# A change to a kernel

A Trainium2 kernel in raw Bass. Each change is traced through the code before it is run; then its result is given, and at the end why.

## The inputs

From the reference program:

~~~python
kernel_name = 'mk_flamingo_gated_d1_seqx_r4_893e5c'
~~~

The reference program's inputs, by name, type and shape:

~~~text
x: float32 [4, 512, 512]
itok_BxS_13_99985: int32 [4, 512]
ctx_2048: float32 [4, 512, 512]
g_xattn: float32 [1]
g_ffn: float32 [1]
L0_ffn_gate_W: float32 [6, 512]
L0_ffn_W1: float32 [6, 512, 352]
L0_ffn_b1: float32 [6, 352]
L0_ffn_W2: float32 [6, 352, 512]
L0_ffn_b2: float32 [6, 512]
~~~

## The kernel

This version passes the check below. Parts that the changes do not touch are left out, as marked.

~~~python
from contextlib import ExitStack
import math
import concourse.bass as bass
from concourse import mybir
FP32 = mybir.dt.float32
FP32R = mybir.dt.float32r
BF16 = mybir.dt.bfloat16
FP16 = mybir.dt.float16
I32 = mybir.dt.int32
U32 = mybir.dt.uint32
ALU = mybir.AluOpType
ACT = mybir.ActivationFunctionType
AX_X = mybir.AxisListType.X
P = 128
EPS = 1e-5
VOCAB = 25000
def at_least(engine, sem, value):
    if not (isinstance(value, int) and value <= 0):
        engine.wait_ge(sem, value)
def wait_apart(engine, sem, value, counted):
    engine.wait_ge(sem, value)
    if not isinstance(value, int):
        engine.sem_inc(counted, 1)
class Chain:
    def __init__(self, engine, sem, counted):
        self.engine, self.sem, self.counted, self.at = engine, sem, counted, 0
    def sign(self, ins):
        self.at = self.at + 1
        ins.then_inc(self.sem, 1)
        return self.at
    def wait(self, count, apart=False):
        if apart:
            wait_apart(self.engine, self.sem, count, self.counted)
        else:
            self.engine.wait_ge(self.sem, count)
    def run(self, ins, apart=False):
        self.wait(self.sign(ins), apart)
def flamingo_kernel(nc, x, ids, ctx, g_xattn, g_ffn, gate_w, w1, b1, w2, b2, out):
    B, S, D = x.shape
    E = ctx.shape[0]
    F1 = ctx.shape[1]
    NE, _, F2 = w1.shape
    N = B * S
    KD = D // P
    DS = D + 2
    KF1 = F1 // P
    IDC = N // P
    FIRST_BY_POOL = 3
    LATER_BY_POOL = 3 * IDC // 4
    TILES = N // P + E - 1
    RING = 6
    LOOPED = (TILES - RING + 1) // RING * RING
    AHEAD = 4
    TT = S // P
    EARLY = TT + E - 1
    PREP = TILES - 7
    LATER = TILES - E
    BY_ACT = (1, 2, 5, 6)
    BY_DVE = tuple(n for n in range(E * KD) if n not in BY_ACT)
    FC = -(-F2 // P)
    FM = [min(P, F2 - c * P) for c in range(FC)]
    BIAS_ROW = FM[-1]
    REST = (FC - 1) * P
    W1N = KD * P + KD * REST
    WN = W1N + FC * D
    PARTS = [slice(0, KD * P), slice(KD * P, W1N), slice(W1N, WN)]
    EXPERT_IDS = VOCAB // E
    assert N <= 2048 and AHEAD == E and E + 1 == RING - 1
    assert EARLY < RING + 2 and TILES - 7 > EARLY + 2 and F1 == D and BIAS_ROW % 32 == 0 and FM[-1] < P and B >= 2
    x_rows = x.rearrange("b s d -> (b s) d")
    x1_rows = nc.dram_tensor("x1_scratch", [N + TILES * P, DS], FP32, kind="Internal").ap()
    with ExitStack() as stack:
        def sb(name, shape, dt=FP32):
            return stack.enter_context(nc.sbuf_tensor(name, shape, dt))
        def sem(name):
            return stack.enter_context(nc.semaphore(name))
        banks = [stack.enter_context(nc.psum_tensor(f"bank{i}", [P, 512], FP32)) for i in range(8)]
        hT_ps, aT_ps, y_ps, z_ps = banks[0:4]
        t_ps, hid_ps, o_ps = banks[0:2], banks[2:4], banks[4:8]
        weights = (nc.sbuf_base + 31) // 32 * 32
        w_raw = [sb(f"w_raw{s}", [P, WN]) for s in range(2)]
        w_hi = [sb(f"w_hi{s}", [P, WN], FP32R) for s in range(2)]
        w_lo = [sb(f"w_lo{s}", [P, WN], FP32R) for s in range(2)]
        h = sb("h", [P, D])
        hT_hi = sb("hT_hi", [P, KD, P], FP32R)
        hT_lo = sb("hT_lo", [P, KD, P], FP32R)
        a = sb("a", [P, F1])
        aT_hi = sb("aT_hi", [P, KF1, P], FP32R)
        aT_lo = sb("aT_lo", [P, KF1, P], FP32R)
        ident = sb("ident", [P, P])
        neg_ident = sb("neg_ident", [P, P], FP32R)
        ones = sb("ones", [P, P])
        act_last = sb("act_last", [P, S])
        X1B = TT * DS
        CTX = E * KD * F1 * 4
        FIRST = [TT * D * 4, 2 * S * 4, KD * S * 4, KD * S * 4, X1B * 4]
        region = (nc.sbuf_base + 31) // 32 * 32
        sb("region", [P, (2 * CTX + sum(FIRST)) // 4])
        def at(name, shape, dt, offset):
            return nc.alloc_sbuf_tensor_at(name, shape, dt, offset=region + offset)
        ctx_hi = at("ctx_hi", [P, E * KD * F1], FP32R, 0)
        ctx_lo = at("ctx_lo", [P, E * KD * F1], FP32R, CTX)
        raw_ctx = at("raw_ctx", [P, E, KF1, D], FP32, 2 * CTX)
        place = [2 * CTX + sum(FIRST[:i]) for i in range(len(FIRST))]
        h2 = at("h2", [P, TT * D], FP32, place[0])
        act = at("act", [P, 2, S], FP32, place[1])
# ... lines 107 to 112 left out
        def hT_of(j):
            return (hT1_hi, hT1_lo) if j == 1 else (hT_hi, hT_lo)
        def hT_bank(j):
            return aT_ps if j == 1 else hT_ps
        def z_bank(j):
            return y_ps if j == 0 else z_ps
        x1_odd = at("x1_odd", [P, X1B], FP32, (2 * KD + FC) * S * 4)
        def x1_of(b, start, size):
            return (x1_odd if b % 2 else x1_even)[:, start:start + size]
        def part_of(tensor, piece):
            if piece == 1:
                return tensor[:, PARTS[1]].rearrange("p (k f) -> p k f", k=KD)[:, :, 0:F2 - P]
            if piece == 0:
                return tensor[:, PARTS[0]].rearrange("p (k f) -> p k f", k=KD)
            return tensor[:, PARTS[2]]
        def h2T_of(b, k):
            place = slice((b % 2) * (KD * S) + k * S, (b % 2) * (KD * S) + (k + 1) * S)
            if b == 0:
                place = slice(k * S, (k + 1) * S)
                return h2T_hi0[:, place], h2T_lo0[:, place]
            return ctx_hi[:, place], ctx_lo[:, place]
        b1_rows = sb("b1_rows", [NE, F2])
# ... lines 135 to 139 left out
        def table(*shape):
            start = used[0]
            used[0] = start + math.prod(shape)
            assert used[0] <= WN - D
            flat = w_raw[0][:, start:used[0]]
            if len(shape) == 1:
                return flat
            return flat.rearrange("p (a b) -> p a b", b=shape[1])
        col_i = table(P).bitcast(I32)
        col = sb("col", [P, P])
        part_i = sb("part_i", [P, 1], I32)
        part = sb("part", [P, 1])
# ... lines 152 to 181 left out
        DIGITS = 2
        tile_hot = w_raw[0][:, 0:IDC * DIGITS * LATER // 2].bitcast(FP16).rearrange("p (c g j) -> p c g j", g=DIGITS, j=LATER)
        slot_hot = w_raw[1][:, 0:IDC * P // 2].bitcast(FP16).rearrange("p (c s) -> p c s", s=P)
        FIRST_AT = IDC * P // 2
# ... lines 186 to 224 left out
        ctx_here = [sem(f"ctx_here{e}") for e in range(E)]
        iota_made, ones_made, consts_made = sem("iota_made"), sem("ones_made"), sem("consts_made")
        tables_made = sem("tables_made")
        dve_step, pool_step = sem("dve_step"), sem("pool_step")
        ctxT_done, ctx_hi_done, ctx_lo_done = sem("ctxT_done"), sem("ctx_hi_done"), sem("ctx_lo_done")
        rowcnt_done, counts_done, tile_hot_done = sem("rowcnt_done"), sem("counts_done"), sem("tile_hot_done")
        pslot_done, token_made = sem("pslot_done"), sem("token_made")
# ... lines 232 to 242 left out
        y_done, y_taken, x1_ready = sem("y_done"), sem("y_taken"), sem("x1_ready")
        x1_here, h2_ready = [sem(f"x1_here{t}") for t in range(TT)], sem("h2_ready")
        h2T_done, h2T_hi_done, h2T_lo_done = sem("h2T_done"), sem("h2T_hi_done"), sem("h2T_lo_done")
        logit_done, neg_max_ready = sem("logit_done"), sem("neg_max_ready")
        expo_done, gate_ready, mix1_ready = sem("expo_done"), sem("gate_ready"), sem("mix1_ready")
        mix_spread, mix_ready = sem("mix_spread"), sem("mix_ready")
        w1_here = [sem(f"w1_here{s}") for s in range(2)]
        w1_rest_here = [sem(f"w1_rest_here{s}") for s in range(2)]
        w2_here = [sem(f"w2_here{s}") for s in range(2)]
        hi_done = [sem(f"hi_done{s}") for s in range(2)]
        lo_done = [sem(f"lo_done{s}") for s in range(2)]
        hid_done, gelu_done, a2_ready = sem("hid_done"), sem("gelu_done"), sem("a2_ready")
        pair_done, o_done, o_taken, out_stored = sem("pair_done"), sem("o_done"), sem("o_taken"), sem("out_stored")
        pads_made, waited = sem("pads_made"), sem("waited")
        tiles_landed, warmed = sem("tiles_landed"), sem("warmed")
        ctx_rest_done, ctx_lo_by_act = sem("ctx_rest_done"), sem("ctx_lo_by_act")
        block = stack.enter_context(nc.Block())
        W2_DMAS = 3
        primed = (o_taken, out_stored, gelu_done, a2_ready)
        def wait_primed(engine, sem, value):
            engine.wait_ge(sem, value + 1)
        def wait_pair(engine, b, s):
            if s == 0:
                engine.wait_ge(pair_done, b + 1)
            else:
                engine.wait_ge(o_done, TT * (b + 1))
        @block.sync
        def _(sp):
            sp.dma_start(ids_i[:, :], ids.rearrange("b s -> (b s)").rearrange("(p c) -> p c", c=IDC)).then_inc(ids_here, 16)
            for e in range(E):
                sp.dma_start(raw_ctx[:, e], ctx[e].rearrange("(k p) d -> p k d", p=P)).then_inc(ctx_here[e], 16)
            for counted in primed:
                sp.sem_inc(counted, 1)
            def announce(k, r):
                sp.wait_ge(gathered[r], 16 * k + 16)
                sp.sem_inc(x_ready, 1)
            for k in range(0, PREP // RING):
                for r in range(RING):
                    announce(k, r)
            def load_x1(b):
                for t in range(TT):
                    sp.dma_start(x1_of(b, t * DS, DS),
                                 x1_rows[bass.ds(b * S + t * P, P), :]).then_inc(x1_here[t], 16)
            def load_experts(b):
                wait_apart(sp, gate_ready, b + 1, waited)
                full = (FC - 1) * P
                chosen = [sp.value_load(top_idx[0:1, s:s + 1], min_val=0, max_val=NE - 1) for s in range(2)]
                for s, e in enumerate(chosen):
                    if b > 0:
                        sp.wait_ge(lo_done[s], len(PARTS) * b)
                    raw = w_raw[s]
                    for piece, width in ((0, slice(0, P)), (1, slice(P, F2))):
                        sp.dma_start(part_of(raw, piece),
                                     w1[bass.ds(e, 1), :, width].rearrange("o (k p) f -> p (o k) f", p=P)
                                     ).then_inc((w1_here if width.start == 0 else w1_rest_here)[s], 16)
                    sp.dma_start(raw[:, W1N:W1N + (FC - 1) * D].rearrange("p (c d) -> p c d", d=D),
                                 w2[bass.ds(e, 1), 0:full].rearrange("o (c p) d -> p (o c) d", p=P)).then_inc(w2_here[s], 16)
                    last = raw[:, W1N + (FC - 1) * D:WN]
                    sp.dma_start(last[0:FM[-1], :], w2[bass.ds(e, 1), full:F2].rearrange("o f d -> (o f) d")).then_inc(w2_here[s], 16)
                    sp.dma_start(last[BIAS_ROW:BIAS_ROW + 1, :], b2[bass.ds(e, 1), :]).then_inc(w2_here[s], 16)
            def store(b):
                for t in range(TT):
                    wait_apart(sp, o_taken, TT * b + t + 2, waited)
                    sp.dma_start(out.rearrange("b s d -> (b s) d")[bass.ds(b * S + t * P, P), :],
                                 x1_of(b, t * DS, D)).then_inc(out_stored, 16)
            sp.wait_ge(ctxT_done, E * KD)
            sp.wait_ge(tiles_landed, EARLY)
            load_x1(0)
            for j in range(PREP // RING * RING, TILES):
                announce(j // RING, j % RING)
            sp.wait_ge(rows_done, 1)
            sp.wait_ge(pads_made, 3)
            load_experts(0)
            sp.wait_ge(tiles_landed, TILES)
            for b in range(0, B - 1):
                wait_apart(sp, h2_ready, TT * b + TT, waited)
                wait_apart(sp, out_stored, 16 * TT * b + 1, waited)
                load_x1(b + 1)
                load_experts(b + 1)
                store(b)
            store(B - 1)
            wait_primed(sp, out_stored, 16 * TT * B)
        @block.gpsimd
        def _(pool):
# ... lines 327 to 340 left out
            for c in range(FIRST_BY_POOL):
                pool.tensor_scalar(first_slot[:, c, :], col_h[:, :], rank[:, c:c + 1], None, ALU.is_equal).then_inc(first_slot_done, 1)
            def gather(j, r):
                pool.indirect_dma_start(x_ring[:, r * DS:r * DS + D], None, x_rows,
                                        bass.IndirectOffsetOnAxis(get_rows[:, j:j + 1], 0)).then_inc(gathered[r], 16)
            def inverse_root(j):
                pool.wait_ge(ve_ready, j + 1)
                pool.tensor_tensor(rstd1[:, :], ve1[:, :], half[:, 0:1],
                                   ALU.pow).then_inc(rstd_ready, 1)
            def scatter(j, r):
                pool.wait_ge(x1_ready, j + 1)
                deviation = x_ring[:, (r + 1) * DS - 1:(r + 1) * DS]
                chain.run(pool.tensor_tensor(deviation, deviation, half[:, 0:1], ALU.pow), apart=True)
                pool.indirect_dma_start(x1_rows, bass.IndirectOffsetOnAxis(put_rows[:, j:j + 1], 0),
                                        x_ring[:, r * DS:(r + 1) * DS], None).then_inc(scattered[r], 16)
            def landed(j):
                pool.wait_ge(scattered[j % RING], 16 * (j // RING) + 16)
                pool.sem_inc(tiles_landed, 1)
# ... lines 359 to 364 left out
            for c in range(LATER_BY_POOL):
                if c == LATER_BY_POOL // 2:
                    inverse_root(2)
                pool.tensor_scalar(slot_hot[:, c, :], col_h[:, :], pslot[:, c:c + 1], None, ALU.is_equal).then_inc(slot_hot_done, 1)
            inverse_root(E - 1)
            pool.wait_ge(routed, 2)
# ... lines 371 to 385 left out
                if j + RING - 1 < TILES:
                    gather(j + RING - 1, (j - 1) % RING)
                if j + AHEAD < TILES:
                    inverse_root(j + AHEAD)
            landed(TILES - 1)
        @block.vector
        def _(dve):
            chain = Chain(dve, dve_step, waited)
            run = chain.run
            dve.wait_ge(iota_made, 3)
            dve.tensor_copy(part[:, :], part_i[:, :]).then_inc(dve_step, 1)
            chain.at = 1
            run(dve.tensor_copy(col[:, :], col_i[:, :]))
            dve.tensor_scalar(ident[:, :], col[:, :], part[:, 0:1], None, ALU.is_equal).then_inc(consts_made, 1)
            dve.tensor_scalar(below[:, :], col[:, :], part[:, 0:1], None, ALU.is_gt).then_inc(consts_made, 1)
            dve.tensor_scalar(neg_ident[:, :], col[:, :], part[:, 0:1], -1.0, ALU.is_equal, ALU.mult).then_inc(consts_made, 1)
            dve.wait_ge(ones_made, 2)
            dve.tensor_scalar(early[:, :], ones[:, :], part[:, 0:1], float(S // IDC), ALU.mult, ALU.is_lt).then_inc(consts_made, 1)
            dve.tensor_copy(col_h[:, :], col[:, :]).then_inc(tables_made, 1)
            dve.memset(eps_row[:, 0:1], 0.0).then_inc(tables_made, 1)
            dve.memset(eps_row[:, 1:2], EPS).then_inc(tables_made, 1)
            dve.tensor_copy(slot[:, :], slot_i[:, :]).then_inc(tables_made, 1)
            dve.memset(least[:, 0, :], 1.0).then_inc(tables_made, 1)
            dve.memset(least[:, E, :], 0.0).then_inc(tables_made, 1)
            dve.memset(scan0[:, 0:1], 0.0).then_inc(tables_made, 1)
            dve.wait_ge(token_made, 1)
            dve.tensor_copy(token_h[:, :], token_i[:, :]).then_inc(tables_made, 1)
            dve.wait_ge(ids_here, 16)
            run(dve.tensor_copy(ids_f[:, :], ids_i[:, :]))
            for e in range(1, E):
                dve.tensor_scalar(least[:, e, :], ids_f[:, :], float(e * EXPERT_IDS), None, ALU.is_ge).then_inc(tables_made, 1)
# ... lines 417 to 420 left out
            flat = member[:, :, :].rearrange("p e c -> p (e c)")
            run(dve.tensor_tensor_scan(scan0[:, 1:1 + E * IDC], ones[:, 0:E * IDC], flat, 0.0, ALU.mult, ALU.add))
            dve.memset(prob[:, :], -1.0).then_inc(pads_made, 1)
            dve.wait_ge(counts_done, 1)
            prefix, counts = hT_ps[:, 0:E], hT_ps[:, E:3 * E]
            SHIFT = P.bit_length() - 1
            def by_expert(values):
                return values.unsqueeze(2).to_broadcast([P, E, IDC])
            ranked = chain.sign(dve.scalar_tensor_tensor(base[:, :], prefix, -1.0, scan0[:, 0:E * IDC:IDC], ALU.add, ALU.subtract))
            tiles = chain.sign(dve.tensor_scalar(cnt_i[:, :], counts, 1.0, -1.0, ALU.max, ALU.add))
# ... lines 431 to 434 left out
            chain.wait(ranked)
            ranked = chain.sign(dve.tensor_tensor(ranks[:, :, :], ranks[:, :, :], member[:, :, :], ALU.mult))
            chain.wait(tiles)
            tiles = chain.sign(dve.tensor_copy(ntile[:, :], ntile_i[:, :]))
# ... lines 439 to 442 left out
            dve.tensor_tensor(first_hot[:, :, 0, :], by_column, token_h[:, :].unsqueeze(2).to_broadcast([P, IDC, E]),
                              ALU.mult).then_inc(first_hot_done, 1)
            dve.wait_ge(rank_made, 1)
            for c in range(FIRST_BY_POOL, IDC):
                dve.tensor_scalar(first_slot[:, c, :], col_h[:, :], rank[:, c:c + 1], None, ALU.is_equal).then_inc(first_slot_done, 1)
            chain.wait(tiles)
            tiles = chain.sign(dve.tensor_tensor(ntile[:, E:2 * E], ntile[:, E:2 * E], ntile[:, 0:E], ALU.subtract))
            slots = chain.sign(dve.tensor_scalar(rank_i[:, :], rank[:, :], -float(P), None, ALU.add))
            def rows_of(place, bank, size, signal):
                run(dve.scalar_tensor_tensor(unused[:, place], bank[:, size:2 * size], 1.0, slot[:, place], ALU.subtract, ALU.mult))
                run(dve.tensor_tensor(rows_f[:, place], bank[:, 0:size], unused[:, place], ALU.subtract))
                dve.tensor_scalar(get_rows[:, place], rows_f[:, place], float(N - 1), None, ALU.min).then_inc(signal, 1)
                dve.tensor_copy(put_rows[:, place], rows_f[:, place]).then_inc(signal, 1)
            dve.wait_ge(first_rows_done, 1)
            rows_of(slice(0, E), aT_ps, E, first_routed)
            def ring_row(j, start, size):
                return x_ring[:, bass.ds((j % RING) * DS + start, size)]
            def rows_statistics(j):
                wait_apart(dve, x_ready, j + 1, waited)
                run(dve.bn_stats(stats1[:, :], ring_row(j, 0, D)), apart=True)
                run(dve.bn_aggr(mv1[:, :], stats1[:, :]))
                dve.tensor_scalar(ve1[:, :], mv1[:, 1:2], EPS, None, ALU.add).then_inc(ve_ready, 1)
            def residual(j, bank=y_ps):
                dve.wait_ge(y_done, j + 1)
                place = ring_row(j, 0, D)
                dve.scalar_tensor_tensor(place, bank[:, :], tg[:, 0:1], place, ALU.mult, ALU.add).then_inc(y_taken, 1)
                wait_apart(dve, y_taken, j + 1, waited)
                run(dve.bn_stats(stats2[:, :], ring_row(j, 0, D)), apart=True)
                run(dve.bn_aggr(mv2[:, :], stats2[:, :]))
                dve.tensor_tensor(ring_row(j, D, 2), mv2[:, :], eps_row[:, :], ALU.add).then_inc(x1_ready, 1)
            def normalise(j):
                dve.wait_ge(rstd_ready, j + 1)
                at_least(dve, hT_done, j)
                dve.tensor_scalar(h[:, :], ring_row(j, 0, D), mv1[:, 0:1], rstd1[:, :],
                                  ALU.subtract, ALU.mult).then_inc(h_ready, 1)
            def h_low(j):
                dve.wait_ge(hT_hi_done, j + 1)
                hi, lo = hT_of(j)
                dve.tensor_tensor(lo[:, :, :].rearrange("p k t -> p (k t)"), hT_bank(j)[:, :],
                                  hi[:, :, :].rearrange("p k t -> p (k t)").bitcast(FP32),
                                  ALU.subtract).then_inc(hT_lo_done, 1)
            def a_low(j, bank=aT_ps, hi=aT_hi, lo=aT_lo):
                dve.wait_ge(aT_hi_done, j + 1)
                dve.tensor_tensor(lo[:, :, :].rearrange("p k t -> p (k t)"), bank[:, :],
                                  hi[:, :, :].rearrange("p k t -> p (k t)").bitcast(FP32),
                                  ALU.subtract).then_inc(aT_lo_done, 1)
            def up(j):
                dve.wait_ge(silu_done, j + 1)
                dve.tensor_tensor(a[:, :], z_bank(j)[:, :], a[:, :], ALU.mult).then_inc(a_ready, 1)
            def ctx_low(n):
                dve.wait_ge(ctx_hi_done, n + 1)
                dve.tensor_tensor(ctx_lo[:, n * F1:(n + 1) * F1], o_ps[n % 4][:, :],
                                  ctx_hi[:, n * F1:(n + 1) * F1].bitcast(FP32), ALU.subtract).then_inc(ctx_lo_done, 1)
            ctx_low(0)
            chain.wait(slots)
            owned = chain.sign(dve.tensor_single_scalar(ptile_i[:, :], rank_i[:, :], SHIFT, ALU.logical_shift_right))
            slots = chain.sign(dve.tensor_single_scalar(pslot_i[:, :], rank_i[:, :], P - 1, ALU.bitwise_and))
            ctx_low(3)
            chain.wait(slots)
            dve.tensor_copy(pslot[:, :], pslot_i[:, :]).then_inc(pslot_done, 1)
            owned = chain.sign(dve.tensor_copy(own_tile[:, :], ptile_i[:, :]))
            tiles = chain.sign(dve.tensor_tensor_scan(ends[:, :], ones[:, 0:2 * E], ntile[:, :], float(E), ALU.mult, ALU.add))
            ctx_low(4)
            chain.wait(tiles)
            tiles = chain.sign(dve.tensor_tensor(starts[:, :], ends[:, :], ntile[:, :], ALU.subtract))
            rows_statistics(0)
            ctx_low(7)
            normalise(0)
            rows_statistics(1)
            dve.wait_ge(tg_done, 1)
            h_low(0)
            normalise(1)
            tiles = chain.sign(dve.tensor_tensor(shift[:, :], starts[:, E:2 * E], ends[:, 0:E], ALU.subtract))
            ctx_low(8)
            own = own_tile[:, :].unsqueeze(1).to_broadcast([P, E, IDC])
            tiled = chain.sign(dve.tensor_tensor(jump[:, :, :], own, by_expert(ntile[:, 0:E]), ALU.is_ge))
            ctx_low(9)
            chain.wait(tiled)
            tiled = chain.sign(dve.tensor_tensor(jump[:, :, :], jump[:, :, :], by_expert(shift[:, :]), ALU.mult))
            h_low(1)
            up(0)
            rows_statistics(2)
            chain.wait(tiled)
            tiled = chain.sign(dve.tensor_tensor(jump[:, :, :], jump[:, :, :], by_expert(starts[:, 0:E]), ALU.add))
            ctx_low(10)
            normalise(2)
            chain.wait(tiled)
            tiled = chain.sign(dve.tensor_tensor(jump[:, :, :], jump[:, :, :], member[:, :, :], ALU.mult))
            ctx_low(11)
            chain.wait(tiled)
            tiled = chain.sign(dve.tensor_reduce(ahead[:, :], jump[:, :, :].rearrange("p e c -> p c e"), AX_X, ALU.add))
# ... lines 534 to 538 left out
            for c in range(LATER_BY_POOL, IDC):
                dve.tensor_scalar(slot_hot[:, c, :], col_h[:, :], pslot[:, c:c + 1], None, ALU.is_equal).then_inc(slot_hot_done, 1)
            chain.wait(tiled)
            ones_part = tile_hot[:, :, 1, :]
            run(dve.tensor_tensor(ones_part, col_h[:, E:TILES].unsqueeze(1).to_broadcast([P, IDC, LATER]),
                                  ptile[:, :].unsqueeze(2).to_broadcast([P, IDC, LATER]), ALU.is_equal))
            dve.tensor_tensor(tile_hot[:, :, 0, :], ones_part, token_h[:, :].unsqueeze(2).to_broadcast([P, IDC, LATER]),
                              ALU.mult).then_inc(tile_hot_done, 1)
            ctx_low(12)
            rows_statistics(3)
            ended_by = chain.sign(dve.tensor_tensor(ended[:, :, :], col[:, E:TILES].unsqueeze(2).to_broadcast([P, LATER, 2 * E]),
                                                    ends[:, :].unsqueeze(1).to_broadcast([P, LATER, 2 * E]), ALU.is_ge))
            ctx_low(13)
            chain.wait(ended_by)
            ended_by = chain.sign(dve.tensor_reduce(te[:, :], ended[:, :, 0:2 * E - 1], AX_X, ALU.add))
            ctx_low(14)
            chain.wait(ended_by)
            run(dve.scalar_tensor_tensor(te_i[:, :], ended[:, :, E - 1], -float(E), te[:, :], ALU.mult, ALU.add))
# ... lines 557 to 567 left out
            def ffn_normalise(b, ts=range(TT)):
                at_least(dve, h2T_done, KD * b)
                for t in ts:
                    dve.wait_ge(x1_here[t], 16 * b + 16)
                    dve.tensor_scalar(h2[:, t * D:(t + 1) * D], x1_of(b, t * DS, D), x1_of(b, t * DS + D, 1),
                                      x1_of(b, t * DS + D + 1, 1), ALU.subtract, ALU.mult).then_inc(h2_ready, 1)
            def ffn_h_low(b, banks, ks=range(KD)):
                for k in ks:
                    dve.wait_ge(h2T_hi_done, KD * b + k + 1)
                    hi, lo = h2T_of(b, k)
                    dve.tensor_tensor(lo, banks[k % len(banks)][:, :], hi.bitcast(FP32),
                                      ALU.subtract).then_inc(h2T_lo_done, 1)
            def scale_logits(b):
                dve.wait_ge(logit_done, b + 1)
                run(dve.tensor_scalar(logit[:, :], t_ps[0][0:1, 0:NE], 1.0 / S, None, ALU.mult))
                dve.tensor_reduce(neg_max[:, :], logit[:, :], AX_X, ALU.max, negate=True).then_inc(neg_max_ready, 1)
            def choose(b):
                dve.wait_ge(expo_done, b + 1)
                run(dve.reciprocal(einv[:, :], esum[:, :]))
                run(dve.tensor_scalar(prob[:, 0:NE], expo[:, :], einv[:, 0:1], None, ALU.mult), apart=True)
                run(dve.max(top[:, :], prob[:, :]), apart=True)
                dve.max_index(top_idx[:, :], top[:, :], prob[:, :]).then_inc(gate_ready, 1)
                run(dve.tensor_tensor(tsum[:, :], top[:, 0:1], top[:, 1:2], ALU.add))
                run(dve.reciprocal(tinv[:, :], tsum[:, :]))
                dve.tensor_scalar(mix1[:, :], top[:, 0:2], tinv[:, 0:1], tg[0:1, 1:2],
                                  ALU.mult, ALU.mult).then_inc(mix1_ready, 1)
            def spread_mix(b):
                dve.wait_ge(mix_spread, b + 1)
                dve.tensor_copy(mix[:, bass.ds((b % 2) * 2, 2)], t_ps[1][:, 0:2]).then_inc(mix_ready, 1)
            def split_low(b, s, piece):
                dve.wait_ge(hi_done[s], len(PARTS) * b + piece + 1)
                dve.tensor_tensor(part_of(w_lo[s], piece), part_of(w_raw[s], piece), part_of(w_hi[s], piece).bitcast(FP32),
                                  ALU.subtract).then_inc(lo_done[s], 1)
            def weigh(b, s, c):
                dve.wait_ge(gelu_done, (2 * b + s) * FC + c + 2)
                if 2 * b + s > 0:
                    wait_pair(dve, *divmod(2 * b + s - 1, 2))
                if s == 0 and c == 0:
                    dve.wait_ge(mix_ready, b + 1)
                rows = P if c < FC - 1 else BIAS_ROW + 1
                src = act[0:rows, c % 2, :] if c < FC - 1 else act_last[0:rows, :]
                w = mix[0:rows, bass.ds((b % 2) * 2 + s, 1)]
                run(dve.tensor_scalar(a2_hi[0:rows, c, :], src, w, None, ALU.mult))
                dve.scalar_tensor_tensor(a2_lo[0:rows, c, :], src, w, a2_hi[0:rows, c, :].bitcast(FP32),
                                         ALU.mult, ALU.subtract).then_inc(a2_ready, 1)
            def finish(b):
                for t in range(TT):
                    dve.wait_ge(o_done, TT * b + t + 1)
                    place = x1_of(b, t * DS, D)
                    dve.tensor_tensor(place, o_ps[t][:, :], place, ALU.add).then_inc(o_taken, 1)
            for j in range(PREP, TILES):
                if j == PREP + 5:
# ... lines 620 to 645 left out
            def batch(b, more):
                for c in range(FC):
                    weigh(b, 0, c)
                    if b == 0 and c == 0:
                        split_low(0, 0, 2)
                    if c < 2:
                        split_low(b, 1, c)
                if more:
                    ffn_normalise(b + 1)
                split_low(b, 1, 2)
                if more:
                    ffn_h_low(b + 1, t_ps)
                    scale_logits(b + 1)
                    choose(b + 1)
                for c in range(FC):
                    weigh(b, 1, c)
                if more:
                    spread_mix(b + 1)
                    for piece in range(len(PARTS)):
                        split_low(b + 1, 0, piece)
                finish(b)
            for b in range(0, B - 1):
                batch(b, True)
            batch(B - 1, False)
        @block.scalar
        def _(sc):
# ... lines 672 to 675 left out
            def h_high(j):
                sc.wait_ge(hT_done, j + 1)
                at_least(sc, z_done, j if j > 1 else 0)
                sc.activation(hT_of(j)[0][:, :, :].rearrange("p k t -> p (k t)"), hT_bank(j)[:, :], ACT.Copy).then_inc(hT_hi_done, 1)
            def a_high(j):
                sc.wait_ge(aT_done, j + 1)
                at_least(sc, y_done, j)
                sc.activation(aT_hi[:, :, :].rearrange("p k t -> p (k t)"), aT_ps[:, :], ACT.Copy).then_inc(aT_hi_done, 1)
            def silu_of(j):
                sc.wait_ge(z_done, j + 1)
                sc.activation(a[:, :], z_bank(j)[:, :], ACT.Silu).then_inc(silu_done, 1)
            warming = Chain(sc, warmed, waited)
            def bring_tables(function):
                warming.run(sc.activation(warm[:, :], tg[0:1, :], function))
            def ctx_high(n):
                sc.wait_ge(ctxT_done, n + 1)
                sc.activation(ctx_hi[:, n * F1:(n + 1) * F1], o_ps[n % 4][:, :], ACT.Copy).then_inc(ctx_hi_done, 1)
            def ctx_low_alone(n):
                sc.wait_ge(ctx_rest_done, BY_ACT.index(n) + 1)
                sc.activation(ctx_lo[:, n * F1:(n + 1) * F1], o_ps[n % 4][:, :], ACT.Copy).then_inc(ctx_lo_by_act, 1)
            sc.wait_ge(tanh_in, 1)
            sc.activation(tg[:, :], z_ps[:, 0:2], ACT.Tanh).then_inc(tg_done, 1)
            sc.wait_ge(tg_done, 1)
            bring_tables(ACT.Silu)
            sc.wait_ge(gwT_done, 1)
            sc.activation(gwT[:, :, :], y_ps[:, 0:KD * NE].rearrange("p (k e) -> p k e", e=NE), ACT.Copy).then_inc(gwT_copied, 1)
            for c in range(FC):
                sc.activation(b1T[0:FM[c], c, :], y_ps[0:FM[c], (KD + c) * NE:(KD + c + 1) * NE], ACT.Copy).then_inc(gwT_copied, 1)
            for n in range(0, 4):
                ctx_high(n)
            ctx_low_alone(1)
            ctx_low_alone(2)
            ctx_high(4)
            ctx_high(5)
            ctx_high(6)
            ctx_low_alone(5)
            ctx_high(7)
            ctx_low_alone(6)
            ctx_high(8)
            ctx_high(9)
            h_high(0)
            ctx_high(10)
            ctx_high(11)
            h_high(1)
            silu_of(0)
            ctx_high(12)
            a_high(0)
            h_high(2)
            silu_of(1)
            ctx_high(13)
            ctx_high(14)
            ctx_high(15)
            for j in range(2, PREP):
                a_high(j - 1)
                silu_of(j)
                h_high(j + 1)
            def ffn_h_high(b, banks):
                for k in range(KD):
                    sc.wait_ge(h2T_done, KD * b + k + 1)
                    sc.activation(h2T_of(b, k)[0], banks[k % len(banks)][:, :],
                                  ACT.Identity, accum_out=hsum[:, k:k + 1]).then_inc(h2T_hi_done, 1)
            def exponents(b):
                sc.wait_ge(neg_max_ready, b + 1)
                sc.activation(expo[:, :], logit[:, :], ACT.Exp, bias=neg_max[:, 0:1],
                              accum_out=esum[:, 0:1]).then_inc(expo_done, 1)
            def split_high(b, s, piece):
                here, each = ((w1_here[s], 16), (w1_rest_here[s], 16), (w2_here[s], 16 * W2_DMAS))[piece]
                sc.wait_ge(here, each * (b + 1))
                if b > 0:
                    wait_pair(sc, b - 1, s)
                sc.activation(part_of(w_hi[s], piece), part_of(w_raw[s], piece), ACT.Copy).then_inc(hi_done[s], 1)
            def gelu_of(b, s, c, e):
                k = s * FC + c
                sc.wait_ge(hid_done, 2 * FC * b + k + 1)
                rows = FM[c]
                dst = act[:, c % 2, :] if c < FC - 1 else act_last[0:rows, :]
                wait_primed(sc, a2_ready, 2 * FC * b + max(k - FC + 1, 0))
                sc.activation(dst, hid_ps[k % 2][0:rows, :], ACT.Gelu, bias=b1T[0:rows, c, bass.ds(e, 1)]).then_inc(gelu_done, 1)
            for j in range(PREP, TILES):
# ... lines 755 to 758 left out
                if j == PREP + 2:
                    ffn_h_high(0, o_ps)
                if j == PREP + 3:
                    exponents(0)
# ... lines 763 to 766 left out
            sc.wait_ge(aT_done, TILES)
            sc.activation(hT_hi[:, :, :].rearrange("p k t -> p (k t)"), hT_ps[:, :], ACT.Copy).then_inc(aT_hi_done, 1)
            split_high(0, 0, 2)
            sc.wait_ge(gwT_copied, 1 + FC)
            def batch(b, more):
                bring_tables(ACT.Gelu)
                wait_apart(sc, gate_ready, b + 1, waited)
                chosen = [sc.value_load(top_idx[0:1, s:s + 1], min_val=0, max_val=NE - 1) for s in range(2)]
                gelu_of(b, 0, 0, chosen[0])
                split_high(b, 1, 0)
                split_high(b, 1, 1)
                gelu_of(b, 0, 1, chosen[0])
                split_high(b, 1, 2)
                for c in range(2, FC):
                    gelu_of(b, 0, c, chosen[0])
                if more:
                    ffn_h_high(b + 1, t_ps)
                    bring_tables(ACT.Exp)
                    exponents(b + 1)
                    bring_tables(ACT.Gelu)
                for c in range(FC):
                    gelu_of(b, 1, c, chosen[1])
                if more:
                    for piece in range(len(PARTS)):
                        split_high(b + 1, 0, piece)
            for b in range(0, B - 1):
                batch(b, True)
            batch(B - 1, False)
        @block.tensor
        def _(pe):
            pe.wait_ge(consts_made, 4)
            pe.wait_ge(ones_made, 2)
            pe.wait_ge(rowcnt_done, 1)
            pe.matmul(hT_ps[:, 0:E], below[:, :], rowcnt[:, :], start=True, stop=True)
            pe.matmul(hT_ps[:, E:2 * E], early[:, :], rowcnt[:, :], start=True, stop=True)
            pe.matmul(hT_ps[:, 2 * E:3 * E], ones_h[:, :], rowcnt[:, :], start=True, stop=True).then_inc(counts_done, 1)
            def spread_gates():
                pe.wait_ge(gates_here, 32)
                pe.matmul(z_ps[:, 0:2], ones[0:1, :], gates_in[0:1, :], start=True, stop=True).then_inc(tanh_in, 1)
            def turn_small_tables():
                pe.wait_ge(gw_here, 32)
                for k in range(KD):
                    pe.transpose(y_ps[:, k * NE:(k + 1) * NE], gw_rows[:, k * P:(k + 1) * P], ident[0:NE, 0:NE])
                for c in range(FC):
                    last = pe.transpose(y_ps[0:FM[c], (KD + c) * NE:(KD + c + 1) * NE], b1_rows[:, c * P:c * P + FM[c]],
                                        ident[0:NE, 0:NE])
                last.then_inc(gwT_done, 1)
            def invert(bank, slots, tiles, size):
                for c in range(IDC):
                    last = pe.matmul(bank[:, 0:DIGITS * size], slots[:, c, :],
                                     tiles[:, c].rearrange("p g j -> p (g j)"), start=(c == 0), stop=(c == IDC - 1))
                return last
            def split_product(dst, stationary, moving, first, last):
                s_hi, s_lo = stationary
                m_hi, m_lo = moving
                pe.matmul(dst, s_hi, m_lo, start=first, stop=False)
                pe.matmul(dst, s_hi, m_hi, start=False, stop=False)
                return pe.matmul(dst, s_lo, m_hi, start=False, stop=last)
            def transpose_h(j):
                pe.wait_ge(h_ready, j + 1)
                at_least(pe, hT_lo_done, j if j > 1 else 0)
                for k in range(KD):
                    last = pe.transpose(hT_bank(j)[:, k * P:(k + 1) * P], h[:, k * P:(k + 1) * P], ident[:, :])
                last.then_inc(hT_done, 1)
            def transpose_a(j, bank=aT_ps):
                pe.wait_ge(a_ready, j + 1)
                if j == 0:
                    pe.wait_ge(hT_lo_done, 2)
                at_least(pe, aT_lo_done, j)
                for k in range(KF1):
                    last = pe.transpose(bank[:, k * P:(k + 1) * P], a[:, k * P:(k + 1) * P], ident[:, :])
                last.then_inc(aT_done, 1)
            def expert_of(j):
                return j if j < E else pe.value_load(te_i[0:1, bass.ds(j - E, 1)], min_val=0, max_val=E - 1)
            def expert_product(e, dst, src_hi, src_lo, lo_done, count, first_wait=None, middle=None, between=None):
                def product(k, src, weights, first, last):
                    return pe.matmul(dst[:, :], src[:, k, :], weights[:, bass.ds(e * (KD * F1) + k * F1, F1)],
                                     start=first, stop=last)
                for k in range(KD):
                    product(k, src_hi, ctx_hi, k == 0, False)
                if first_wait:
                    first_wait()
                for k in range(KD):
                    product(k, src_hi, ctx_lo, False, False)
                if middle:
                    middle()
                pe.wait_ge(lo_done, count)
                for k in range(KD):
                    if between and k == KD - 1:
                        between()
                    last = product(k, src_lo, ctx_hi, False, k == KD - 1)
                return last
            def by_act_until(n):
                return sum(m < n for m in BY_ACT)
            def by_dve_until(n):
                return sum(m < n for m in BY_DVE)
            def first_product(j, e, middle=None):
                def low_context():
                    pe.wait_ge(ctx_lo_by_act, by_act_until((j + 1) * KD))
                    pe.wait_ge(ctx_lo_done, by_dve_until((j + 1) * KD))
                pe.wait_ge(hT_hi_done, j + 1)
                at_least(pe, a_ready, j if j > 1 else 0)
                if j < E:
                    pe.wait_ge(ctx_hi_done, (j + 1) * KD)
                hi, lo = hT_of(j)
                expert_product(e, z_bank(j), hi, lo, hT_lo_done, j + 1, low_context if j < E else None,
                               middle).then_inc(z_done, 1)
            def second_product(j, e, between=None):
                pe.wait_ge(aT_hi_done, j + 1)
                at_least(pe, y_taken, j)
                expert_product(e, y_ps, aT_hi, aT_lo, aT_lo_done, j + 1, between=between).then_inc(y_done, 1)
            def transpose_ctx(n):
                e, k = divmod(n, KD)
                if k == 0:
                    pe.wait_ge(ctx_here[e], 16)
                if n >= 4 and n - 4 in BY_ACT:
                    pe.wait_ge(ctx_lo_by_act, by_act_until(n - 3))
                elif n >= 4:
                    pe.wait_ge(ctx_lo_done, by_dve_until(n - 3))
                for m in range(KF1):
                    last = pe.transpose(o_ps[n % 4][:, m * P:(m + 1) * P], raw_ctx[:, e, m, k * P:(k + 1) * P], ident[:, :])
                last.then_inc(ctxT_done, 1)
            def rest_of_ctx(n):
                pe.wait_ge(ctx_hi_done, n + 1)
                e, k = divmod(n, KD)
                for m in range(KF1):
                    pe.matmul(o_ps[n % 4][:, m * P:(m + 1) * P], raw_ctx[:, e, m, k * P:(k + 1) * P],
                              ident[:, :], is_transpose=True, start=(m == 0), stop=False)
                pe.matmul(o_ps[n % 4][:, :], neg_ident[:, :], ctx_hi[:, n * F1:(n + 1) * F1],
                          start=False, stop=True).then_inc(ctx_rest_done, 1)
            spread_gates()
            turn_small_tables()
            transpose_ctx(0)
            transpose_ctx(1)
            transpose_ctx(2)
            pe.wait_ge(first_slot_done, IDC)
            pe.wait_ge(first_hot_done, 2)
            invert(aT_ps, first_slot, first_hot, E).then_inc(first_rows_done, 1)
            rest_of_ctx(1)
            transpose_ctx(3)
            rest_of_ctx(2)
            transpose_ctx(4)
            transpose_ctx(5)
            transpose_ctx(6)
            rest_of_ctx(5)
            transpose_ctx(7)
            rest_of_ctx(6)
            for n in range(8, 12):
                transpose_ctx(n)
            transpose_h(0)
            first_product(0, 0, lambda: transpose_h(1))
            transpose_ctx(12)
            first_product(1, 1)
            transpose_a(0)
            transpose_h(2)
            transpose_ctx(13)
            transpose_ctx(14)
            second_product(0, 0)
            transpose_ctx(15)
            pe.wait_ge(slot_hot_done, IDC)
            pe.wait_ge(tile_hot_done, 1)
            pe.wait_ge(ctx_lo_done, by_dve_until(13))
            invert(o_ps[0], slot_hot, tile_hot, LATER).then_inc(rows_done, 1)
            def tile_step(j):
                if j == E:
                    pe.wait_ge(routed, 2)
                e_before, e = expert_of(j - 1), expert_of(j)
                transpose_a(j - 1)
                first_product(j, e)
                transpose_h(j + 1)
                second_product(j - 1, e_before)
            for j in range(2, PREP):
                tile_step(j)
            def transpose_h2(b, ks):
                pe.wait_ge(h2_ready, TT * b + TT)
                for k in ks:
                    if k == 1:
                        pe.wait_ge(mix_ready, b)
                    pe.wait_ge(h2T_lo_done, KD * b + max(k - 1, 0))
                    for t in range(TT):
                        last = pe.transpose(t_ps[k % 2][:, t * P:(t + 1) * P],
                                            h2[:, t * D + k * P:t * D + (k + 1) * P], ident[:, :])
                    last.then_inc(h2T_done, 1)
            def transpose_first_h2():
                pe.wait_ge(h2_ready, TT)
                for k in range(KD):
                    for t in range(TT):
                        last = pe.transpose(o_ps[k][:, t * P:(t + 1) * P],
                                            h2[:, t * D + k * P:t * D + (k + 1) * P], ident[:, :])
                    last.then_inc(h2T_done, 1)
            def logits(b):
                if isinstance(b, int) and b == 0:
                    pe.wait_ge(h2T_hi_done, KD)
                    pe.wait_ge(hT_lo_done, PREP + 4)
                else:
                    pe.wait_ge(h2T_hi_done, KD * b + KD)
                    pe.wait_ge(h2T_lo_done, KD * b + KD - 1)
                for k in range(KD):
                    last = pe.matmul(t_ps[0][0:1, 0:NE], hsum[:, k:k + 1], gwT[:, k, :], start=(k == 0), stop=(k == KD - 1))
                last.then_inc(logit_done, 1)
            def spread_mix(b):
                pe.wait_ge(mix1_ready, b + 1)
                pe.matmul(t_ps[1][:, 0:2], ones[0:1, :], mix1[:, :], start=True, stop=True).then_inc(mix_spread, 1)
            def hidden(b, s, more=False):
                for c in range(FC):
                    k6 = s * FC + c
# ... lines 973 to 1029 left out
            def batch(b, more):
                hidden(b, 0)
                output(b, 0, full)
                if more and b > 0:
                    transpose_h2(b + 1, (0, 1))
                output(b, 0, [FC - 1], range(0, TT // 2))
                if more:
                    transpose_h2(b + 1, (2, 3) if b > 0 else (0, 1))
                output(b, 0, [FC - 1], range(TT // 2, TT)).then_inc(pair_done, 1)
                if more and b > 0:
                    logits(b + 1)
                elif more:
                    transpose_h2(b + 1, (2, 3))
                hidden(b, 1, more)
                output(b, 1, full)
                output(b, 1, [FC - 1])
# ... lines 1046 to 1048 left out
_INS = ["x", "itok_BxS_13_99985", "ctx_2048", "g_xattn", "g_ffn", "L0_ffn_gate_W", "L0_ffn_W1", "L0_ffn_b1",
        "L0_ffn_W2", "L0_ffn_b2"]
def kernel(**inputs):
# ... lines 1052 to 1057 left out
    for name in _INS:
        a = _np.ascontiguousarray(inputs[name])
        arrays[f"in_{name}"] = a
        args.append(nc.dram_tensor(f"in_{name}", a.shape, _mybir.dt.from_np(a.dtype), kind="ExternalInput").ap())
    shape = inputs["x"].shape
    args.append(nc.dram_tensor("out_0", shape, _mybir.dt.float32, kind="ExternalOutput").ap())
# ... lines 1064 to 1067 left out
~~~

## The check

Each version is built for the chip and then run in the instruction-level simulator with its race detector on. The run must end, and the outputs must be finite and agree with the reference within bounds. A version can fail by a data race, a semaphore race, a deadlock, NaN or inf, wrong values, a read of memory that it has not written, or a refusal by the build. The simulator fills memory that was never written with NaN and refuses most reads of bytes that still belong to an earlier tile.

## Change 1, to the kernel above

~~~diff
--- before.py
+++ after.py
@@ -55,8 +55,6 @@
     EARLY = TT + E - 1
     PREP = TILES - 7
     LATER = TILES - E
-    BY_ACT = (1, 2, 5, 6)
-    BY_DVE = tuple(n for n in range(E * KD) if n not in BY_ACT)
     FC = -(-F2 // P)
     FM = [min(P, F2 - c * P) for c in range(FC)]
     BIAS_ROW = FM[-1]
@@ -88,7 +86,6 @@
         aT_hi = sb("aT_hi", [P, KF1, P], FP32R)
         aT_lo = sb("aT_lo", [P, KF1, P], FP32R)
         ident = sb("ident", [P, P])
-        neg_ident = sb("neg_ident", [P, P], FP32R)
         ones = sb("ones", [P, P])
         act_last = sb("act_last", [P, S])
         X1B = TT * DS
@@ -255,7 +252,6 @@
         pair_done, o_done, o_taken, out_stored = sem("pair_done"), sem("o_done"), sem("o_taken"), sem("out_stored")
         pads_made, waited = sem("pads_made"), sem("waited")
         tiles_landed, warmed = sem("tiles_landed"), sem("warmed")
-        ctx_rest_done, ctx_lo_by_act = sem("ctx_rest_done"), sem("ctx_lo_by_act")
         block = stack.enter_context(nc.Block())
         W2_DMAS = 3
         primed = (o_taken, out_stored, gelu_done, a2_ready)
@@ -398,7 +394,6 @@
             run(dve.tensor_copy(col[:, :], col_i[:, :]))
             dve.tensor_scalar(ident[:, :], col[:, :], part[:, 0:1], None, ALU.is_equal).then_inc(consts_made, 1)
             dve.tensor_scalar(below[:, :], col[:, :], part[:, 0:1], None, ALU.is_gt).then_inc(consts_made, 1)
-            dve.tensor_scalar(neg_ident[:, :], col[:, :], part[:, 0:1], -1.0, ALU.is_equal, ALU.mult).then_inc(consts_made, 1)
             dve.wait_ge(ones_made, 2)
             dve.tensor_scalar(early[:, :], ones[:, :], part[:, 0:1], float(S // IDC), ALU.mult, ALU.is_lt).then_inc(consts_made, 1)
             dve.tensor_copy(col_h[:, :], col[:, :]).then_inc(tables_made, 1)
@@ -497,21 +492,25 @@
             chain.wait(slots)
             owned = chain.sign(dve.tensor_single_scalar(ptile_i[:, :], rank_i[:, :], SHIFT, ALU.logical_shift_right))
             slots = chain.sign(dve.tensor_single_scalar(pslot_i[:, :], rank_i[:, :], P - 1, ALU.bitwise_and))
-            ctx_low(3)
+            ctx_low(1)
             chain.wait(slots)
             dve.tensor_copy(pslot[:, :], pslot_i[:, :]).then_inc(pslot_done, 1)
             owned = chain.sign(dve.tensor_copy(own_tile[:, :], ptile_i[:, :]))
             tiles = chain.sign(dve.tensor_tensor_scan(ends[:, :], ones[:, 0:2 * E], ntile[:, :], float(E), ALU.mult, ALU.add))
+            ctx_low(2)
+            ctx_low(3)
             ctx_low(4)
             chain.wait(tiles)
             tiles = chain.sign(dve.tensor_tensor(starts[:, :], ends[:, :], ntile[:, :], ALU.subtract))
             rows_statistics(0)
-            ctx_low(7)
+            ctx_low(5)
             normalise(0)
             rows_statistics(1)
+            ctx_low(6)
             dve.wait_ge(tg_done, 1)
             h_low(0)
             normalise(1)
+            ctx_low(7)
             tiles = chain.sign(dve.tensor_tensor(shift[:, :], starts[:, E:2 * E], ends[:, 0:E], ALU.subtract))
             ctx_low(8)
             own = own_tile[:, :].unsqueeze(1).to_broadcast([P, E, IDC])
@@ -690,9 +689,6 @@
             def ctx_high(n):
                 sc.wait_ge(ctxT_done, n + 1)
                 sc.activation(ctx_hi[:, n * F1:(n + 1) * F1], o_ps[n % 4][:, :], ACT.Copy).then_inc(ctx_hi_done, 1)
-            def ctx_low_alone(n):
-                sc.wait_ge(ctx_rest_done, BY_ACT.index(n) + 1)
-                sc.activation(ctx_lo[:, n * F1:(n + 1) * F1], o_ps[n % 4][:, :], ACT.Copy).then_inc(ctx_lo_by_act, 1)
             sc.wait_ge(tanh_in, 1)
             sc.activation(tg[:, :], z_ps[:, 0:2], ACT.Tanh).then_inc(tg_done, 1)
             sc.wait_ge(tg_done, 1)
@@ -701,18 +697,8 @@
             sc.activation(gwT[:, :, :], y_ps[:, 0:KD * NE].rearrange("p (k e) -> p k e", e=NE), ACT.Copy).then_inc(gwT_copied, 1)
             for c in range(FC):
                 sc.activation(b1T[0:FM[c], c, :], y_ps[0:FM[c], (KD + c) * NE:(KD + c + 1) * NE], ACT.Copy).then_inc(gwT_copied, 1)
-            for n in range(0, 4):
+            for n in range(0, 10):
                 ctx_high(n)
-            ctx_low_alone(1)
-            ctx_low_alone(2)
-            ctx_high(4)
-            ctx_high(5)
-            ctx_high(6)
-            ctx_low_alone(5)
-            ctx_high(7)
-            ctx_low_alone(6)
-            ctx_high(8)
-            ctx_high(9)
             h_high(0)
             ctx_high(10)
             ctx_high(11)
@@ -794,7 +780,7 @@
             batch(B - 1, False)
         @block.tensor
         def _(pe):
-            pe.wait_ge(consts_made, 4)
+            pe.wait_ge(consts_made, 3)
             pe.wait_ge(ones_made, 2)
             pe.wait_ge(rowcnt_done, 1)
             pe.matmul(hT_ps[:, 0:E], below[:, :], rowcnt[:, :], start=True, stop=True)
@@ -856,14 +842,9 @@
                         between()
                     last = product(k, src_lo, ctx_hi, False, k == KD - 1)
                 return last
-            def by_act_until(n):
-                return sum(m < n for m in BY_ACT)
-            def by_dve_until(n):
-                return sum(m < n for m in BY_DVE)
             def first_product(j, e, middle=None):
                 def low_context():
-                    pe.wait_ge(ctx_lo_by_act, by_act_until((j + 1) * KD))
-                    pe.wait_ge(ctx_lo_done, by_dve_until((j + 1) * KD))
+                    pe.wait_ge(ctx_lo_done, (j + 1) * KD)
                 pe.wait_ge(hT_hi_done, j + 1)
                 at_least(pe, a_ready, j if j > 1 else 0)
                 if j < E:
@@ -879,21 +860,11 @@
                 e, k = divmod(n, KD)
                 if k == 0:
                     pe.wait_ge(ctx_here[e], 16)
-                if n >= 4 and n - 4 in BY_ACT:
-                    pe.wait_ge(ctx_lo_by_act, by_act_until(n - 3))
-                elif n >= 4:
-                    pe.wait_ge(ctx_lo_done, by_dve_until(n - 3))
+                if n >= 4:
+                    pe.wait_ge(ctx_lo_done, n - 3)
                 for m in range(KF1):
                     last = pe.transpose(o_ps[n % 4][:, m * P:(m + 1) * P], raw_ctx[:, e, m, k * P:(k + 1) * P], ident[:, :])
                 last.then_inc(ctxT_done, 1)
-            def rest_of_ctx(n):
-                pe.wait_ge(ctx_hi_done, n + 1)
-                e, k = divmod(n, KD)
-                for m in range(KF1):
-                    pe.matmul(o_ps[n % 4][:, m * P:(m + 1) * P], raw_ctx[:, e, m, k * P:(k + 1) * P],
-                              ident[:, :], is_transpose=True, start=(m == 0), stop=False)
-                pe.matmul(o_ps[n % 4][:, :], neg_ident[:, :], ctx_hi[:, n * F1:(n + 1) * F1],
-                          start=False, stop=True).then_inc(ctx_rest_done, 1)
             spread_gates()
             turn_small_tables()
             transpose_ctx(0)
@@ -902,15 +873,8 @@
             pe.wait_ge(first_slot_done, IDC)
             pe.wait_ge(first_hot_done, 2)
             invert(aT_ps, first_slot, first_hot, E).then_inc(first_rows_done, 1)
-            rest_of_ctx(1)
-            transpose_ctx(3)
-            rest_of_ctx(2)
-            transpose_ctx(4)
-            transpose_ctx(5)
-            transpose_ctx(6)
-            rest_of_ctx(5)
-            transpose_ctx(7)
-            rest_of_ctx(6)
+            for n in range(3, 8):
+                transpose_ctx(n)
             for n in range(8, 12):
                 transpose_ctx(n)
             transpose_h(0)
@@ -925,7 +889,7 @@
             transpose_ctx(15)
             pe.wait_ge(slot_hot_done, IDC)
             pe.wait_ge(tile_hot_done, 1)
-            pe.wait_ge(ctx_lo_done, by_dve_until(13))
+            pe.wait_ge(ctx_lo_done, 13)
             invert(o_ps[0], slot_hot, tile_hot, LATER).then_inc(rows_done, 1)
             def tile_step(j):
                 if j == E:
~~~

### Trace

1. The diff, hunk by hunk.
   - Setup: `BY_ACT` and `BY_DVE` go.
   - SBUF: `neg_ident` [P, P] FP32R goes, so 512 bytes per partition are freed.
   - Semaphores: `ctx_rest_done` and `ctx_lo_by_act` go.
   - Vector, constants: the write of `neg_ident` with its `consts_made` increment goes.
   - Vector, context: `ctx_low(1)`, `(2)`, `(5)`, `(6)` are added and `ctx_low(3)`, `(7)` move. They touch banks `o_ps[n % 4]`, `ctx_hi`, `ctx_lo` and `ctx_lo_done`.
   - Scalar: `ctx_low_alone` and its four calls go; `ctx_high(0..9)` becomes one loop.
   - Tensor, first wait: `consts_made` 4 becomes 3.
   - Tensor, `low_context`: one wait on `ctx_lo_done` of `(j + 1) * KD`.
   - Tensor, `transpose_ctx`: for n >= 4, one wait on `ctx_lo_done` of `n - 3`.
   - Tensor, `rest_of_ctx` and its calls go; `transpose_ctx(3..7)` runs as a loop.
   - Tensor, before the second `invert`: the wait becomes 13.

2. `consts_made`. The printed increments left are `ident`, `below` and `early`, which is three. `pe.wait_ge(consts_made, 3)` therefore asks for all of them. No printed line still reads `neg_ident`; its only reader was the removed `rest_of_ctx`. This closes.

3. Removed names. `by_act_until` and `by_dve_until` were used in `low_context`, `transpose_ctx` and the wait before `invert`, and all three are rewritten. `ctx_rest_done` had its wait in `ctx_low_alone` and its increment in `rest_of_ctx`, both gone. `ctx_lo_by_act` was waited on only in the two rewritten places. No printed use is left dangling. SBUF use only shrinks, so no space sum is needed.

4. Values. Does `ctx_lo` receive what it should for n = 1, 2, 5, 6? Previously a PSUM bank was rebuilt as the transpose minus `ctx_hi` and copied. Now `ctx_low(n)` subtracts `ctx_hi[:, n*F1:(n+1)*F1]` from `o_ps[n % 4]` directly, as for the other n. It has one PSUM tensor input and one SBUF input, which the Trainium skill allows for VectorE (at most one tensor input from PSUM). The slices of `ctx_lo` for all 16 values of n are distinct. The values are sound.

5. Counts. Are prefix counts on `ctx_lo_done` meaningful? They are only if `ctx_low` runs in ascending n. The Vector order is now 0, 1, 2, 3, 4, 5, 6, 7, 8, 9, 10, 11, 12, 13, 14 in the printed lines, each incrementing by 1. So `ctx_lo_done >= n - 3` means that `ctx_low(0)` to `ctx_low(n - 4)` are done. For n = 4 that is 1, for n = 8 it is 5, and for n = 11 it is 8. The bank reused by `transpose_ctx(n)` is `o_ps[n % 4]`, whose previous user is n - 4. The guard covers both the subtracting read and, through `ctx_hi_done`, the Scalar read before it. The bank reuse is protected, provided the waits can be met.

6. Can the waits be met? The engine queues have to be interleaved by hand. E * KD is 16, from the printed calls up to 15. `AHEAD == E` and `E + 1 == RING - 1` give E = 4 with `RING = 6`, so KD = 4.
   Tensor: `transpose_ctx(0)`, `(1)`, `(2)`, `invert(aT_ps...)`, `transpose_ctx(3)` to `(11)`, and only then `transpose_h(0)`.
   Scalar: `ctx_high(0)` to `(9)`, then `h_high(0)`.
   Vector: `ctx_low(0)`, then 1, 2, 3, 4, `rows_statistics(0)`, `ctx_low(5)`, `normalise(0)`, `rows_statistics(1)`, `ctx_low(6)`, wait `tg_done`, `h_low(0)`, `normalise(1)`, `ctx_low(7)`.

7. First trips. Vector waits `first_rows_done` in front of `rows_of`, which the Tensor queue gives after three context transposes. Then `ctx_low(0)` waits `ctx_hi_done >= 1`, given by `ctx_high(0)` after `ctxT_done >= 1`. `ctx_lo_done` becomes 1 and `transpose_ctx(4)` may run. `ctx_low(1)`, `(2)`, `(3)` follow with `ctxT_done` up to 4, which needs no `ctx_lo_done`. `ctx_low(4)` needs `transpose_ctx(4)`, already allowed. This part advances.

8. Middle trip. After `ctx_low(4)`, `ctx_lo_done` is 5, so `transpose_ctx(8)` may run. `rows_statistics(0)` waits `x_ready`, fed by gathers on Pool and the Sync queue; some Pool lines are left out, but the same wait stood at that place before. `ctx_low(5)` makes 6 and frees `transpose_ctx(9)`. `ctx_low(6)` makes 7 and frees `transpose_ctx(10)`, whose wait is 10 - 3 = 7.

9. Next on the Tensor queue is `transpose_ctx(11)`. It waits `pe.wait_ge(ctx_lo_done, n - 3)`, that is 8. The eighth increment is that of `ctx_low(7)`, which now stands after `h_low(0)` and `normalise(1)` on the Vector queue.
   What does `h_low(0)` need? `dve.wait_ge(hT_hi_done, j + 1)`, so 1.
   Who gives it? `h_high(0)` on Scalar, which begins with `sc.wait_ge(hT_done, j + 1)`, so 1.
   Who gives `hT_done`? Only `last.then_inc(hT_done, 1)` in `transpose_h`, whose first call, `transpose_h(0)`, is after the loop `for n in range(8, 12)` and so after `transpose_ctx(11)`.
   The cycle is closed: Tensor waits for `ctx_low(7)`, Vector stands at `h_low(0)` in front of it, Scalar stands at `h_high(0)`, and Tensor cannot reach `transpose_h(0)`.

10. Could something escape the cycle? Each engine runs its own program in order, and a semaphore wait in that program holds what follows. The Trainium skill lets only TensorE's LDWEIGHTS move ahead of matmuls, which passes no explicit wait. Another source of `ctx_lo_done`: the printed increment is in `ctx_low` only, and the unprinted Vector stretches before this point come ahead of that helper's definition. Another source of `hT_hi_done`: `h_high` only in the printed code, and Scalar is at its first call.
    The old code avoided this. `by_dve_until(8)` was 4, namely n = 0, 3, 4, 7, and `ctx_low(7)` stood before `normalise(0)`, ahead of `h_low(0)`.

11. The remaining places. `low_context` for j = 0 asks 4 and for j = 1 asks 8; both follow `transpose_ctx(11)`, so neither is reached. The wait of 13 before the second `invert` asks for `ctx_low(12)`, the last earlier user of `o_ps[0]`, which is the right prefix. Lines left out of `hidden`, `output` and `kernel` play no part this early.

12. Weighing. Values, counts and bank guards are consistent. The one fault found is the three-engine cycle around `transpose_ctx(11)`, `h_low(0)` and `h_high(0)`. It holds on every schedule, since it rests on program order and fixed counts, and no output is written before it. The forecast is that the run stops with Tensor, Vector and Scalar waiting on each other.

Verdict before the run: it deadlocks (chance of passing: 2 in 100).

### Result

The version deadlocked.

~~~text
DeadlockException: Deadlock detected!
simulate(): machine quiescent with 37 timeline(s) still parked — deadlock:
  core 0 I-1664: parked on SemWait { wait: SyncWait { sync_type: semaphore, id: 149, ant_name: Some("hT_done"), wait_mode: sem_ge_imm, wait_value: Some(1), wait_reg: None }, receive_overhead_ns: 8 }
  core 0 I-2319: parked on SemWait { wait: SyncWait { sync_type: semaphore, id: 115, ant_name: Some("ctx_lo_done"), wait_mode: sem_ge_imm, wait_value: Some(8), wait_reg: None }, receive_overhead_ns: 29 }
[cut]
~~~

## Trying a fix

Step 9 found this fault. Of the two printed lines, `ctx_lo_done` at 8 is Tensor's wait in `transpose_ctx(11)`, and `hT_done` at 1 is Scalar's in `h_high(0)`. The message is cut before Vector's wait. `ctx_low(7)` has to stand before `h_low(0)`.

~~~diff
--- before.py
+++ after.py
@@ -508,8 +508,8 @@
             rows_statistics(1)
             ctx_low(6)
+            ctx_low(7)
             dve.wait_ge(tg_done, 1)
             h_low(0)
             normalise(1)
-            ctx_low(7)
             tiles = chain.sign(dve.tensor_tensor(shift[:, :], starts[:, E:2 * E], ends[:, 0:E], ALU.subtract))
             ctx_low(8)
~~~

`ctx_low(7)` needs only `ctx_hi_done` at 8, which Scalar gives before `h_high(0)`, so `transpose_ctx(11)` and then `transpose_h(0)` can run. The order stays ascending, so every prefix count holds. The later waits of 9, 10, 11 and 12 are met by `ctx_low(8)` to `ctx_low(11)` without another cycle. What remains is a left-out wait on `consts_made`, or a race that the deadlock hid; both seem unlikely. Chance of passing: 90 in 100.

The patched version passed the check.

The pass confirms that moving `ctx_low(7)` in front of `h_low(0)` cures the fault; the patched version was not run on a chip. It keeps all that the change set out to do and adds no wait. The wait for `tg_done`, `h_low(0)` and `normalise(1)` now stand behind the eighth subtraction; with Tensor's order as it is, `h_low(0)` could not run before that subtraction in any case. Tensor's order is the other place to mend: `transpose_h(0)` could stand ahead of `transpose_ctx(11)`.

## Why change 1 failed

A wait in an engine's program holds what follows, so an increment that stands behind a wait cannot help to meet that wait. This rests on program order and fixed counts, not on timing.

Before the change `transpose_ctx(11)` asked for 4 increments, from n = 0, 3, 4 and 7, and `ctx_low(7)` stood before `normalise(0)`.

A chip would hang too: the Trainium skill names an unsatisfiable set of semaphore waits as a usual cause of hangs.

The trace in hindsight. Steps 6 and 9 decided it, and they hold. The prefix counts of step 5 recount rightly: 1, 5 and 8 for n = 4, 8 and 11. The patched version keeps the ascending `ctx_low` calls, so its pass also supports steps 4 and 5. Step 2 leaned on printed increments of `consts_made` only, and step 8 on left-out Pool lines for `x_ready`; the pass shows that those waits are met as well.

To carry over. When work moves from one engine to another and a wait becomes a longer prefix count, find the call that gives the last increment and check that neither it nor anything ahead of it on its engine needs, directly or through a third engine, something the waiting engine issues after that wait.
